# A change to a kernel

A Trainium2 kernel in Tile. Each change is traced through the code before it is run; then its result is given, and at the end why.

## The inputs

From the reference program:

~~~python
kernel_name = 'mk_adj_preln_d2_adj_512_cc55c8'
def setup_inputs(seed: int = 0):
    np.random.seed(seed)
    _w = jnp.asarray
    def _rec_inputs():
        import jax
        import jax.numpy as jnp
        _gk = jax.random.key(seed)
        x = -0.001547 + 1.001 * jax.random.normal(jax.random.fold_in(_gk, 1), (128, 128, 512), jnp.float32)
        _w = (1.0 + jnp.arange(128, dtype=jnp.float32)) ** -0.5
        _w = _w / _w.mean()
        _pij = jnp.clip(0.03125 * _w[:, None] * _w[None, :], 0.0, 1.0)
        _a = jax.random.uniform(jax.random.fold_in(_gk, 2), (128, 128)) < _pij
        _a = jnp.logical_or(_a, jnp.swapaxes(_a, -1, -2))
        _a = jnp.logical_or(_a, jnp.eye(128, dtype=bool))
        _af = _a.astype(jnp.float32)
        _af = _af * jax.random.uniform(jax.random.fold_in(_gk, 3), (128, 128), jnp.float32, 0.05, 0.237401)
        adj = _af
        return x, adj
    x, adj = _rec_inputs()
    def _L0_gnn_setup():
        import jax, jax.numpy as jnp
        import numpy as np
        key = jax.random.key(seed)
        k1, k2, k3, k4 = jax.random.split(key, 4)
        B, D, N = (4, 128, 512)
        scale = 1.0 / np.sqrt(2 * D)
        x = jax.random.normal(k1, (B, D, N), dtype=jnp.float32)
        W1 = jax.random.normal(k2, (D, D), dtype=jnp.float32) * scale
        W2 = jax.random.normal(k3, (D, D), dtype=jnp.float32) * scale
        b = jax.random.normal(k4, (D,), dtype=jnp.float32) * scale
        return {'x': x, 'W1': W1, 'W2': W2, 'b': b}
    _L0_gnn_all = _L0_gnn_setup()
    _L0_gnn_in = {k: v for k, v in _L0_gnn_all.items() if k in ('b', )}
    del _L0_gnn_all
    def _L1_gnn_setup():
        import jax, jax.numpy as jnp
        import numpy as np
        B, N, D = (4, 2048, 512)
        H, HD = (8, 64)
        key = jax.random.key(seed)
        ks = jax.random.split(key, 6)
        x = jax.random.normal(ks[0], (B, N, D), dtype=jnp.float32)
        adj = (jax.random.uniform(ks[1], (N, N)) < 0.1).astype(jnp.float32)
        adj = jnp.maximum(adj, jnp.eye(N, dtype=jnp.float32))
        s = 0.02
        Wq = jax.random.normal(ks[2], (D, H * HD), dtype=jnp.float32) * s
        Wk = jax.random.normal(ks[3], (D, H * HD), dtype=jnp.float32) * s
        Wv = jax.random.normal(ks[4], (D, H * HD), dtype=jnp.float32) * s
        bq = jnp.zeros((H * HD,), dtype=jnp.float32)
        bk = jnp.zeros((H * HD,), dtype=jnp.float32)
        bv = jnp.zeros((H * HD,), dtype=jnp.float32)
        return {'x': x, 'adj': adj, 'Wq': Wq, 'bq': bq, 'Wk': Wk, 'bk': bk, 'Wv': Wv, 'bv': bv}
    _L1_gnn_all = _L1_gnn_setup()
    _L1_gnn_in = {k: v for k, v in _L1_gnn_all.items() if k in ('Wq', 'bq', 'Wk', 'bk', 'Wv', 'bv', )}
    del _L1_gnn_all
    return {
        "x": x,
        "adj": adj,
        "L0_gnn_b": _L0_gnn_in["b"],
        "L1_gnn_Wq": _L1_gnn_in["Wq"],
        "L1_gnn_bq": _L1_gnn_in["bq"],
        "L1_gnn_Wk": _L1_gnn_in["Wk"],
        "L1_gnn_bk": _L1_gnn_in["bk"],
        "L1_gnn_Wv": _L1_gnn_in["Wv"],
        "L1_gnn_bv": _L1_gnn_in["bv"],
    }
~~~

## The kernel

This version passes the check below.

~~~python
from contextlib import ExitStack
import concourse.bass as bass
import concourse.tile as tile
from concourse import mybir
from concourse.masks import make_identity
from concourse._compat import with_exitstack
F32 = mybir.dt.float32
I32 = mybir.dt.int32
AF = mybir.ActivationFunctionType
ALU = mybir.AluOpType
AX = mybir.AxisListType
PSUM = bass.MemoryType.PSUM
P = 128
G = 4
H, HD = 8, 64
HE = HD + 1
NC = 4
Q = 32
NQ = P // Q
EPS = 1e-5
SUM_LO, SUM_HI = 1e-25, 1e25
def general(ctx, tc, x, b0_sb, bq_sb, bk_sb, bv_sb, w, W, adj_sb, adjT, ident, mhalf, out):
    nc = tc.nc
    for name in "qkv":
        nc.sync.dma_start(W[name], w[name].rearrange("(c p) f -> p c f", p=P))
    B, D, N = x.shape
    sb = ctx.enter_context(tc.tile_pool(name="gen", bufs=1))
    ps = ctx.enter_context(tc.tile_pool(name="gen_ps", bufs=1, space=PSUM))
    mask = sb.tile([P, D], F32, name="g_mask")
    nc.vector.tensor_scalar(mask, adj_sb, 0.0, -1e9, op0=ALU.is_equal, op1=ALU.mult)
    mask_h = mask.unsqueeze(1).to_broadcast([P, H, D])
    with tc.For_i(0, B) as b:
        xt = sb.tile([P, N], F32, name="g_x")
        nc.sync.dma_start(xt, x[bass.ds(b, 1)].rearrange("b p n -> p (b n)"))
        st = sb.tile([P, 6], F32, name="g_st")
        mv = sb.tile([P, 2], F32, name="g_mv")
        nc.vector.bn_stats(st, xt)
        nc.vector.bn_aggr(mv, st)
        ve = sb.tile([P, 1], F32, name="g_ve")
        nc.vector.tensor_scalar_add(ve, mv[:, 1:2], EPS)
        rstd = sb.tile([P, 1], F32, name="g_rstd")
        nc.gpsimd.tensor_tensor(rstd, ve, mhalf, op=ALU.pow)
        hn = sb.tile([P, N], F32, name="g_hn")
        nc.vector.tensor_scalar(hn, xt, mv[:, 0:1], 0.0, op0=ALU.subtract, op1=ALU.max)
        nc.scalar.activation(hn, hn, AF.Copy, scale=rstd)
        ph = ps.tile([P, NC, D], F32, name="g_ph")
        for c in range(NC):
            nc.tensor.transpose(ph[:, c, :], hn[:, c * P : (c + 1) * P], ident)
        hT = sb.tile([P, NC, D], F32, name="g_hT")
        nc.scalar.copy(hT, ph)
        pa = ps.tile([P, N], F32, name="g_pa")
        nc.tensor.matmul(pa, adjT, hn, start=True, stop=True)
        amax = sb.tile([P, 1], F32, name="g_amax")
        nc.vector.reduce_max(amax, pa, axis=AX.X)
        c_sb = sb.tile([P, 1], F32, name="g_c")
        nc.vector.tensor_scalar(c_sb, amax, b0_sb, 0.0, op0=ALU.add, op1=ALU.max)
        qkT = []
        for name, bias, scale in (("q", bq_sb, HD ** -0.5), ("k", bk_sb, 1.0)):
            t = sb.tile([P, NC, D], F32, name=f"g_{name}T")
            for f in range(NC):
                pp = ps.tile([P, D], F32, name="g_pp")
                for c in range(NC):
                    nc.tensor.matmul(
                        pp, W[name][:, c, f * P : (f + 1) * P], hT[:, c, :],
                        start=(c == 0), stop=(c == NC - 1),
                    )
                nc.vector.tensor_scalar(
                    t[:, f, :], pp, bias[:, f : f + 1], scale, op0=ALU.add, op1=ALU.mult
                )
            qkT.append(t)
        pv = ps.tile([P, N], F32, name="g_pa")
        for c in range(NC):
            nc.tensor.matmul(
                pv, hT[:, c, :], W["v"][:, c, :], start=(c == 0), stop=(c == NC - 1)
            )
        v = sb.tile([P, N], F32, name="g_v")
        nc.vector.tensor_add(v, pv, bv_sb)
        psc = ps.tile([P, 2, NC, D], F32, name="g_psc")
        for f in range(NC):
            for j in range(2):
                r = slice(j * HD, (j + 1) * HD)
                nc.tensor.matmul(
                    psc[:, j, f, :], qkT[0][r, f, :], qkT[1][r, f, :], start=True, stop=True
                )
        w = sb.tile([P, H, D], F32, name="g_w")
        nc.vector.tensor_tensor(
            w, psc.rearrange("p j f d -> p (j f) d"), mask_h, op=ALU.add
        )
        nmax = sb.tile([P, H], F32, name="g_nmax")
        nc.vector.tensor_reduce(nmax, w, axis=AX.X, op=ALU.max, negate=True)
        ssum = sb.tile([P, H], F32, name="g_ssum")
        for h in range(H):
            nc.scalar.activation(
                w[:, h, :], w[:, h, :], AF.Exp, bias=nmax[:, h : h + 1],
                accum_out=ssum[:, h : h + 1],
            )
        rs = sb.tile([P, 2, NC], F32, name="g_rs")
        nc.vector.reciprocal(rs.rearrange("p j f -> p (j f)"), ssum)
        wT = sb.tile([P, H, D], F32, name="g_wT")
        for half in range(2):
            pw = ps.tile([P, NC, D], F32, name="g_ph")
            for f in range(NC):
                nc.tensor.transpose(pw[:, f, :], w[:, half * NC + f, :], ident)
            nc.vector.tensor_copy(wT[:, half * NC : (half + 1) * NC, :], pw)
        pav = ps.tile([P, NC, 2, HD], F32, name="g_pav")
        for j in range(2):
            for f in range(NC):
                h = 2 * f + j
                nc.tensor.matmul(
                    pav[:, f, j, :], wT[:, j * NC + f, :], v[:, h * HD : (h + 1) * HD],
                    start=True, stop=True,
                )
        o = sb.tile([P, NC, 2, HD], F32, name="g_o")
        nc.vector.tensor_tensor(
            o, pav,
            rs.rearrange("p j f -> p f j").unsqueeze(3).to_broadcast([P, NC, 2, HD]),
            op=ALU.mult,
        )
        y = sb.tile([P, N], F32, name="g_y")
        nc.vector.scalar_tensor_tensor(
            y, xt, c_sb, o.rearrange("p f j d -> p (f j d)"), op0=ALU.add, op1=ALU.add
        )
        nc.sync.dma_start(out[bass.ds(b, 1)].rearrange("b p n -> p (b n)"), y)
@with_exitstack
def tile_adj_preln_d2(
    ctx: ExitStack,
    tc: tile.TileContext,
    x: bass.AP,
    adj: bass.AP,
    b0: bass.AP,
    wq: bass.AP,
    bq: bass.AP,
    wk: bass.AP,
    bk: bass.AP,
    wv: bass.AP,
    bv: bass.AP,
    out: bass.AP,
):
    nc = tc.nc
    B, D, N = x.shape
    NG = B // G
    T = G * D
    HT2 = T // 2
    const = ctx.enter_context(tc.tile_pool(name="const", bufs=1))
    adj_sb = const.tile([P, D], F32, name="adj_sb")
    W = {n: const.tile([P, NC, N], F32, name=f"w{n}_sb") for n in "qkv"}
    WS = {n: const.tile([P, 4, 2, N // 2], F32, name=f"s{n}_sb") for n in "qkv"}
    WB = {
        n: const.tile([P, 4 if n == "v" else 3, 4, P], F32, name=f"ss{n}_sb") for n in "qkv"
    }
    b0_sb = const.tile([P, 1], F32, name="b0_sb")
    bq_sb = const.tile([P, NC], F32, name="bq_sb")
    bk_sb = const.tile([P, NC], F32, name="bk_sb")
    bv_sb = const.tile([P, N], F32, name="bv_sb")
    ident = const.tile([P, P], F32, name="ident")
    mhalf = const.tile([P, 1], F32, name="mhalf")
    adjT = const.tile([P, D], F32, name="adjT")
    live = const.tile([P, D], F32, name="live")
    RS = const.tile([P, B, H], F32, name="RS")
    ones = const.tile([P, 1], F32, name="ones")
    flag = const.tile([1, 1], I32, name="flag")
    V = const.tile([P, G, H, HE], F32, name="v")
    U = const.tile([P, 3, 2, N // 2], F32, name="u")
    T7 = const.tile([P, 2, N // 2], F32, name="t7")
    def fast(ctx):
        xpool = ctx.enter_context(tc.tile_pool(name="xpool", bufs=7))
        proj = ctx.enter_context(tc.tile_pool(name="proj", bufs=2))
        one = ctx.enter_context(tc.tile_pool(name="one", bufs=1))
        work = ctx.enter_context(tc.tile_pool(name="work", bufs=4))
        stat = ctx.enter_context(tc.tile_pool(name="stat", bufs=6))
        ps = ctx.enter_context(tc.tile_pool(name="ps", bufs=1, space=PSUM))
        CNT, w_of, O = [], {}, {}
        X, HN, TB, HT, HB, H2, QT, KT, C, AMAX, WA, RSTD, NMR, PR = ({} for _ in range(14))
        def bank(k):
            return ps.tile([P, 512], F32, name=f"bk{k}")
        def x_of(b):
            return X[b // 2][:, b % 2, :]
        def load(p):
            X[p] = xpool.tile([P, 2, N], F32, name="xp")
            nc.sync.dma_start(X[p], x[2 * p : 2 * p + 2].rearrange("b p n -> p b n"))
        def load_w(eng, name, h):
            src = dict(q=wq, k=wk, v=wv)[name]
            eng.dma_start(
                W[name][:, 2 * h : 2 * h + 2, :],
                src[2 * h * P : (2 * h + 2) * P].rearrange("(c p) f -> p c f", p=P),
            )
        nc.vector.memset(mhalf, -0.5)
        nc.scalar.dma_start(adj_sb, adj)
        for p in range(2):
            X[p] = xpool.tile([P, 2, N], F32, name="xp")
        for i in range(G):
            nc.sync.dma_start(x_of(i), x[i])
        nc.scalar.activation(live[:, 0:1], mhalf, AF.Copy)
        for name in "qkv":
            for h in range(2):
                load_w(nc.sync, name, h)
        nc.gpsimd.dma_start(b0_sb, b0.rearrange("(p o) -> p o", o=1))
        nc.gpsimd.dma_start(bq_sb, bq.rearrange("(c p) -> p c", p=P), allow_slow_non_contiguous=True)
        nc.gpsimd.dma_start(bk_sb, bk.rearrange("(c p) -> p c", p=P), allow_slow_non_contiguous=True)
        nc.gpsimd.dma_start(bv_sb, bv.rearrange("(o f) -> o f", o=1).to_broadcast([P, N]))
        for p in range(2, 5):
            load(p)
        make_identity(nc, ident)
        nc.gpsimd.memset(ones, 1.0)
        nc.gpsimd.memset(V[:, :, :, HD:HE], 1.0)
        pt = bank(0)
        nc.tensor.transpose(pt[:, :D], adj_sb, ident)
        nc.scalar.copy(adjT, pt[:, :D])
        live_h = live.unsqueeze(1).to_broadcast([P, NC, D])
        def norm(m):
            g, i = divmod(m, G)
            if i == 0:
                HT[g] = proj.tile([P, G, NC, D], F32, name="hT")
                AMAX[g] = stat.tile([P, G], F32, name="amax")
                C[g] = stat.tile([P, G], F32, name="c")
            if m < G:
                if m == 0:
                    O[0] = one.tile([P, G, N], F32, name="o")
                HN[m] = O[0][:, m]
            else:
                HN[m] = work.tile([P, N], F32, name="hn", bufs=3)
            st = stat.tile([P, 6], F32, name="st")
            mv = stat.tile([P, 2], F32, name="mv")
            nc.vector.bn_stats(st, x_of(m))
            nc.vector.bn_aggr(mv, st)
            ve = stat.tile([P, 1], F32, name="ve")
            nc.vector.tensor_scalar_add(ve, mv[:, 1:2], EPS)
            rstd = RSTD[m] = stat.tile([P, 1], F32, name="rstd")
            nc.gpsimd.tensor_tensor(rstd, ve, mhalf, op=ALU.pow)
            nmr = NMR[m] = stat.tile([P, 1], F32, name="nmr")
            nc.gpsimd.tensor_scalar(nmr, mv[:, 0:1], rstd, -1.0, op0=ALU.mult, op1=ALU.mult)
        def norm_act(m):
            HN[m] = work.tile([P, N], F32, name="hn", bufs=3)
            neg = stat.tile([P, 1], F32, name="neg", bufs=2)
            sq = stat.tile([P, 1], F32, name="sq", bufs=2)
            nc.scalar.activation(HN[m], x_of(m), AF.Copy, scale=-1.0 / N, accum_out=neg)
            nc.scalar.activation(HN[m], x_of(m), AF.Square, bias=neg, accum_out=sq)
            ve = stat.tile([P, 1], F32, name="ve")
            nc.gpsimd.tensor_scalar(ve, sq, 1.0 / N, EPS, op0=ALU.mult, op1=ALU.add)
            rstd = RSTD[m] = stat.tile([P, 1], F32, name="rstd")
            nc.gpsimd.tensor_tensor(rstd, ve, mhalf, op=ALU.pow)
            nmr = NMR[m] = stat.tile([P, 1], F32, name="nmr")
            nc.gpsimd.tensor_tensor(nmr, neg, rstd, op=ALU.mult)
        def norm_end(m, bv=True):
            nc.scalar.activation(HN[m], x_of(m), AF.Relu, scale=RSTD[m], bias=NMR[m])
            if m >= G and bv:
                add_bv(m)
        def add_bv(m):
            x_m = x_of(m)
            nc.gpsimd.tensor_tensor(x_m, x_m, bv_sb, op=ALU.add)
        def blocks(m):
            g, i = divmod(m, G)
            if i % 2 == 0:
                TB[g] = proj.tile([P, NQ, 2, NC, Q], F32, name="tb")
            nc.vector.transpose(
                TB[g][:, :, i % 2], HN[m].rearrange("p (c q n) -> p q c n", c=NC, q=NQ)
            )
        def move(m):
            g, i = divmod(m, G)
            if i % 2 == 1:
                for a in range(NQ):
                    for q in range(NQ):
                        nc.sync.dma_start(
                            HT[g][q * Q : (q + 1) * Q, i - 1 : i + 1, :, a * Q : (a + 1) * Q],
                            TB[g][a * Q : (a + 1) * Q, q],
                        )
        def transposes(m):
            g, i = divmod(m, G)
            ph = bank(3 + i % 2).rearrange("p (c d) -> p c d", c=NC)
            for c in range(NC):
                nc.tensor.transpose(ph[:, c], HN[m][:, c * P : (c + 1) * P], ident)
            nc.scalar.copy(HT[g][:, i], ph)
        def adjacency(m):
            g, i = divmod(m, G)
            pa = bank(7 if g > 0 else 5 + i % 2)
            nc.tensor.matmul(pa, adjT, HN[m], start=True, stop=True)
            nc.vector.reduce_max(AMAX[g][:, i : i + 1], pa, axis=AX.X)
            if i == G - 1:
                nc.vector.tensor_scalar(C[g], AMAX[g], b0_sb, 0.0, op0=ALU.add, op1=ALU.max)
        def h_quarters(g):
            if g in HB:
                return
            t = HT[g]
            t1 = t[:, 2:4, 0:2]
            if g == 0:
                t1 = one.tile([P, 4, D], F32, name="h23").rearrange("p (t c) d -> p t c d", t=2)
            HB[g] = dict(
                t1=t1,
                b11=t[:, 0:2, 0:2], b12=t[:, 2:4, 0:2], b21=t[:, 0:2, 2:4], b22=t[:, 2:4, 2:4]
            )
        def h_sum(g, k):
            o, a, b = ("t3 b22 b12", "t1 b12 b11", "t2 b22 t1", "t4 b21 t2")[k].split()
            h_quarters(g)
            if o != "t1":
                HB[g][o] = one.tile([P, 2, 2, D], F32, name=f"hs{k}")
            nc.vector.tensor_sub(HB[g][o], HB[g][a], HB[g][b])
        def h_blocks(g, k):
            h_quarters(g)
            b = HB[g]["t4 b22 b21 t1 t3".split()[k]].rearrange("p t c d -> p c t d")
            t = one.tile([P, 4, D], F32, name=f"h2{k}")
            H2[g, k] = [t[:, e] for e in range(4)]
            for o, x, y in (
                (t[:, 0:2], b[:, :, 1], b[:, 0]),
                (t[:, 2], b[:, 1, 1], t[:, 0]),
                (t[:, 3], b[:, 1, 0], t[:, 2]),
            ):
                nc.gpsimd.tensor_tensor(o, x, y, op=ALU.subtract)
        def w_blocks(n, k):
            if k < 3:
                return [WB[n][:, k, e] for e in range(4)]
            if k == 3:
                a = WA[n]["a21"]
                return [a[:, e // 2, e % 2 * P : (e % 2 + 1) * P] for e in range(4)]
            if n == "v":
                return [WB[n][:, 3, e] for e in range(4)]
            return [WA[n][a][:, 0, P : 2 * P] for a in "a22 s4 a12 s1".split()]
        def weight_blocks(eng, n, ks=(3, 2, 0, 1, 4)):
            for k in ks:
                a = WA[n]["a22 s4 a12 s1 s3".split()[k]].rearrange("p c (o f) -> p o c f", o=2)
                s = w_blocks(n, k)
                for o, x, op, y in (
                    (s[0], a[:, 1, 0], ALU.add, a[:, 1, 1]),
                    (s[2], s[0], ALU.subtract, a[:, 0, 0]),
                    (s[1], a[:, 0, 0], ALU.subtract, a[:, 1, 0]),
                    (s[3], a[:, 0, 1], ALU.subtract, s[2]),
                ):
                    eng.tensor_tensor(o, x, y, op=op)
        def weight_sum(eng, n, k):
            if k == 0:
                w = W[n]
                WA[n] = dict(
                    a11=w[:, 0:2, 0:HT2], a21=w[:, 0:2, HT2:N],
                    a12=w[:, 2:4, 0:HT2], a22=w[:, 2:4, HT2:N],
                    **{f"s{j + 1}": WS[n][:, j] for j in range(4)},
                )
            o, a, op, b = ("s1 a21 + a22", "s2 s1 - a11", "s3 a11 - a21", "s4 a12 - s2")[k].split()
            eng.tensor_tensor(
                WA[n][o], WA[n][a], WA[n][b], op=ALU.add if op == "+" else ALU.subtract
            )
        def weight_sums(eng, n):
            for k in range(4):
                weight_sum(eng, n, k)
        class Products:
            def __init__(self, g, n):
                self.g, self.n = g, n
                self.run, self.five = {}, {}
                self.k0 = 3 if n == "q" else 0
                if n == "q":
                    QT[g] = one.tile([P, NC, T], F32, name="qT")
                elif n == "k":
                    KT[g] = one.tile([P, NC, T], F32, name="kT")
                o_t = "(o d) -> p {} o t d" if n == "v" else "(t d) -> p {} o t d"
                r = "t" if n == "v" else "o"
                self.bk = lambda x: x.rearrange(f"p {r} " + o_t.format(""), d=D)
            def dst(self, f, t):
                if self.n == "v":
                    return V[:, 2 * t : 2 * t + 2, 4 * f : 4 * f + 4, 0:HD]
                o = (QT if self.n == "q" else KT)[self.g]
                return o[:, 2 * f : 2 * f + 2, t * HT2 : (t + 1) * HT2]
            def view(self, ap):
                return ap.rearrange("p r (h d) -> p r h d", d=HD) if self.n == "v" else ap
            def mm(self, bank, a, b, first=False, parts=range(4)):
                a, b = WA[self.n][a], HB[self.g][b]
                for i in parts:
                    r, c = divmod(i, 2)
                    if self.n == "v":
                        lhs, rhs = b[:, r, c], a[:, c]
                    else:
                        lhs, rhs = a[:, c, r * P : (r + 1) * P], b[:, :, c]
                    nc.tensor.matmul(
                        bank[:, r, :], lhs, rhs, start=first and i == 0, stop=i == 3,
                        skip_group_check=True,
                    )
            def bank(self, k):
                return bank(self.k0 + k).rearrange("p (r n) -> p r n", r=2)
            def biased(self, out, bank, f):
                if self.n == "v":
                    nc.scalar.copy(out, self.view(bank))
                    return
                bias = bq_sb if self.n == "q" else bk_sb
                for r in range(2):
                    nc.scalar.activation(
                        out[:, r], bank[:, r], AF.Identity,
                        bias=bias[:, 2 * f + r : 2 * f + r + 1],
                    )
            def more(self, to, what):
                nc.vector.tensor_tensor(to, to, what, op=ALU.add)
            def p1(self):
                self.a = self.bank(0)
                self.mm(self.a, "a11", "b11", True)
                self.u = U
                nc.scalar.copy(self.u[:, 0], self.a)
                if self.n == "v":
                    nc.scalar.copy(self.u[:, 1], self.a)
                else:
                    self.biased(self.u[:, 1], self.a, 1)
            def add_pf(self, out, bank, f):
                if self.n == "v":
                    nc.vector.tensor_tensor(out, bank, self.u[:, 0], op=ALU.add)
                    return
                bias = bq_sb if self.n == "q" else bk_sb
                for r in range(2):
                    nc.vector.scalar_tensor_tensor(
                        out[:, r], bank[:, r], bias[:, 2 * f + r : 2 * f + r + 1],
                        self.u[:, 0, r], op0=ALU.add, op1=ALU.add,
                    )
            def add(self, out, bank, more):
                nc.vector.tensor_tensor(out, self.view(bank), self.view(more), op=ALU.add)
            def p6a(self, parts=range(4)):
                if 0 in parts:
                    self.b = self.bank(1)
                self.mm(self.b, "s2", "t2", True, parts)
            def end6(self):
                self.add_pf(self.u[:, 2], self.b, 0)
            def p6(self):
                self.p6a()
                self.end6()
            def p2(self):
                self.mm(self.a, "a12", "b21")
                self.end2()
            def end2(self):
                self.biased(self.dst(0, 0), self.a, 0)
            def p7(self):
                self.mm(self.b, "s3", "t3")
                self.end7()
            def end7(self):
                self.add_pf(self.u[:, 0], self.b, 1)
            def p5(self):
                self.c = self.bank(2)
                self.mm(self.c, "s1", "t1", True)
                self.end5()
            def end5(self):
                self.add(self.dst(1, 1), self.c, self.u[:, 0])
            def p4(self):
                self.mm(self.b, "a22", "t4")
                self.end4()
            def end4(self):
                self.add(self.dst(1, 0), self.b, self.u[:, 1])
            def p3(self):
                self.mm(self.c, "s4", "b22")
                self.end3()
            def end3(self):
                self.add(self.dst(0, 1), self.c, self.u[:, 2])
            def parts_of(self, k):
                i = {4: 0, 3: 1, 2: 2, 5: 3, 7: 4}[k]
                a = WA[self.n]["a22 s4 a12 s1 s3".split()[i]].rearrange("p c (o f) -> p o c f", o=2)
                b = HB[self.g]["t4 b22 b21 t1 t3".split()[i]].rearrange("p t c d -> p c t d")
                return a, b, w_blocks(self.n, i), H2[self.g, i]
            def block_mm(self, out, w, h, start=False):
                lhs, rhs = (h, w) if self.n == "v" else (w, h)
                nc.tensor.matmul(out, lhs, rhs, start=start, stop=True, skip_group_check=True)
            def inner(self, k):
                x = self.bk({5: self.c, 3: self.c, 7: self.b, 4: self.b, 2: self.a}[k])
                a, b, s, t = self.parts_of(k)
                self.block_mm(x[:, 0, 0], a[:, 0, 1], b[:, 1, 0])
                self.block_mm(x[:, 0, 1], s[3], b[:, 1, 1])
                self.block_mm(x[:, 1, 0], a[:, 1, 1], t[3])
            def sums(self, k):
                if k == 5:
                    self.c = self.bank(2)
                    return self.scr[:, 1, 0], self.bk(self.c)[:, 1, 1]
                if k in (3, 4):
                    return self.scr[:, 0, 4 - k], self.scr[:, 1, 4 - k]
                i = {2: (2, 5), 7: (0, 3)}[k][self.n != "q"]
                x = bank(i)
                return x[:, 0:D], x[:, D : 2 * D]
            def first(self, k, start=False):
                if k == 5:
                    self.scr = bank(6).rearrange("p (m k d) -> p m k d", m=2, k=2)
                a, b, s, t = self.parts_of(k)
                self.run[k], self.five[k] = self.sums(k)
                self.block_mm(self.run[k], a[:, 0, 0], b[:, 0, 0], start)
                self.block_mm(self.five[k], s[0], t[0], k == 5)
            def sixth(self, k):
                a, b, s, t = self.parts_of(k)
                self.block_mm(self.run[k], s[2], t[2])
            def seventh(self, k):
                a, b, s, t = self.parts_of(k)
                self.block_mm(self.run[k], s[1], t[1])
            def more(self, to, what):
                while len(what.shape) < len(to.shape):
                    what = what.unsqueeze(1)
                nc.vector.tensor_tensor(to, to, what.to_broadcast(to.shape), op=ALU.add)
            def to(self, k, o, t):
                o_t = "(o d) -> p {} o t d" if self.n == "v" else "(t d) -> p {} o t d"
                r = "t" if self.n == "v" else "o"
                if k == 2:
                    d = self.dst(0, 0)
                    if self.n == "v":
                        return d.rearrange("p t (o h) d -> p o t h d", o=2)[:, o, t]
                    return d.rearrange("p o (t d) -> p o t d", t=2)[:, o, t]
                if k == 5:
                    return self.bk(self.u[:, 0])[:, o, t]
                if k == 7:
                    return self.t[:, o, t]
                u = self.u[:, 1:3]
                return u.rearrange(f"p k {r} " + o_t.format("k"), d=D)[:, :, o, t]
            def add_blocks(self, k, o, t, m):
                if k == 4:
                    what = self.scr[:, 1 if m == 5 else 0]
                    for i in range(2):
                        for j in range(2):
                            if (o == i or o == slice(0, 2)) and (t == j or t == slice(0, 2)):
                                to = self.to(4, i, j)
                                nc.vector.tensor_tensor(to, to, what, op=ALU.add)
                    return
                what = self.five[k] if m == 5 else self.run[k]
                if self.n == "v" and k == 2:
                    what = what.rearrange("p (h d) -> p h d", d=HD)
                self.more(self.to(k, o, t), what)
            def first_to(self, k):
                if k == 7:
                    self.t = self.bk(T7)
                    nc.scalar.copy(self.t[:, 0, 0], self.run[7])
                    nc.scalar.copy(self.t[:, :, 1], self.five[7].unsqueeze(1).to_broadcast([P, 2, D]))
                    return
                self.add_blocks(k, 0, 0, 1)
                if k == 5:
                    self.add_blocks(k, 0, 1, 5)
                else:
                    self.add_blocks(k, slice(0, 2), 1, 5)
            def sixth_to(self, k):
                self.add_blocks(k, 0, 1, 6)
            def terms7(self, i):
                u = self.u[:, i]
                nc.gpsimd.tensor_tensor(u, u, T7, op=ALU.add)
            def seventh_to(self, k):
                if k == 7:
                    nc.scalar.copy(self.t[:, 1, 0], self.run[7])
                    self.add_blocks(7, 1, 1, 7)
                    return
                self.add_blocks(k, 1, slice(0, 2), 7)
        def steps(p, tail):
            t = tail + [lambda: None] * 8
            return [
                [t[0], p.p1],
                [call(p.first, 5, True), call(p.first_to, 5), t[1], call(p.p6a, (0,)), call(p.first, 7, True), call(p.first_to, 7), call(p.p6a, (1,)), call(p.sixth, 5),
                 call(p.sixth_to, 5), call(p.p6a, (2,)), call(p.seventh, 5), call(p.seventh_to, 5),
                 call(p.sixth, 7), call(p.sixth_to, 7), call(p.p6a, (3,)), p.end6],
                [call(p.first, 2, True), call(p.seventh, 7), call(p.seventh_to, 7), call(p.terms7, 0), call(p.inner, 2), p.end2,
                 call(p.first, 4, True), call(p.first, 3), call(p.first_to, 2), call(p.first_to, 4), call(p.terms7, 1)],
                [call(p.inner, 7), p.end7, call(p.inner, 5)],
                [call(p.sixth, 2), call(p.sixth_to, 2), call(p.sixth, 4), call(p.sixth, 3), call(p.sixth_to, 4), p.end5],
                [call(p.inner, 4), call(p.seventh, 2), call(p.seventh_to, 2), call(p.inner, 3),
                 call(p.seventh, 4), call(p.seventh, 3), call(p.seventh_to, 4)],
            ]
        def later(p):
            return [p.end4, p.end3]
        def call(m, *a):
            return lambda: m(*a)
        def plain_q(t, f):
            if t == 0 and f == 0:
                QT[0] = one.tile([P, NC, T], F32, name="qT")
            h = HT[0][:, 2 * t : 2 * t + 2]
            pq = bank(2 * t + f).rearrange("p (r n) -> p r n", r=2)
            for r in range(2):
                for c in range(NC):
                    nc.tensor.matmul(
                        pq[:, r, :], W["q"][:, c, (2 * f + r) * P : (2 * f + r + 1) * P],
                        h[:, :, c], start=r == 0 and c == 0, stop=r == 1 and c == NC - 1,
                        skip_group_check=True,
                    )
            for r in range(2):
                k = 2 * f + r
                nc.scalar.activation(
                    QT[0][:, k, t * HT2 : (t + 1) * HT2], pq[:, r], AF.Identity,
                    bias=bq_sb[:, k : k + 1],
                )
        def spare_tile():
            t = proj.tile([P, NQ, 2, NC, Q], F32, name="tb")
            return t.rearrange("p a i c r -> p (a i c r)")
        def scores(g):
            for i in range(G):
                psc = [bank(2 * i + j).rearrange("p (f d) -> p f d", f=NC) for j in range(2)]
                for f in range(NC):
                    for j in range(2):
                        r = slice(j * HD, (j + 1) * HD)
                        nc.tensor.matmul(
                            psc[j][:, f, :],
                            KT[g][r, f, i * D : (i + 1) * D],
                            QT[g][r, f, i * D : (i + 1) * D],
                            start=True, stop=True,
                        )
                w = w_of[g * G + i] = work.tile([P, 2, NC, D], F32, name="w")
                for j in range(2):
                    nc.scalar.activation(w[:, j], psc[j], AF.Exp, scale=HD ** -0.5)
        def mask(eng, b, j):
            w = w_of[b]
            eng.tensor_tensor(w[:, j], w[:, j], live_h, op=ALU.mult)
        def apply(g, n_last=G):
            o = O[g] = one.tile([P, G, N], F32, name="o")
            parts = []
            for i in range(G):
                b = g * G + i
                w = w_of.pop(b)
                if i % n_last == 0:
                    last = bank(7 if i == 0 else 0)
                main = bank(3 + i)
                for h in range(H):
                    pav, c = (main, h * HE) if h < H - 1 else (last, i % n_last * HE)
                    for k in range(2):
                        r = slice(k * HD, (k + 1) * HD)
                        nc.tensor.matmul(
                            pav[r, c : c + HE], w[:, h % 2, h // 2, r], V[:, i, h, :],
                            start=True, stop=True,
                        )
                parts.append((
                    main[:, 0 : 7 * HE].rearrange("p (h e) -> p h e", e=HE),
                    RS[:, b, 0:7],
                    o[:, i, 0 : 7 * HD].rearrange("p (h d) -> p h d", d=HD),
                ))
                if i % n_last == n_last - 1:
                    i0 = i + 1 - n_last
                    parts.append((
                        last[:, 0 : n_last * HE].rearrange("p (i e) -> p i e", e=HE),
                        RS[:, b + 1 - n_last : b + 1, 7],
                        o[:, i0 : i + 1, 7 * HD : N],
                    ))
            for po, rs, oo in parts:
                nc.vector.reciprocal(rs, po[:, :, HD])
                nc.vector.tensor_tensor(
                    oo, po[:, :, 0:HD],
                    rs.unsqueeze(2).to_broadcast([P, rs.shape[1], HD]), op=ALU.mult,
                )
        def add_c(b):
            x_b = x_of(b)
            nc.scalar.activation(x_b, x_b, AF.Identity, bias=C[b // G][:, b % G : b % G + 1])
        def residual(b, eng=nc.vector):
            y = O[b // G][:, b % G]
            eng.tensor_tensor(y, x_of(b), y, op=ALU.add)
            nc.sync.dma_start(out[b], y)
        def count(b0, b1):
            r = RS[:, b0:b1].rearrange("p b h -> p (b h)")
            ok = (spare_tile() if b0 == 0 else live)[:, 0 : (b1 - b0) * H]
            cnt = const.tile([P, 1], F32, name=f"cnt{len(CNT)}")
            CNT.append(cnt)
            nc.vector.tensor_single_scalar(ok, r, SUM_LO, op=ALU.is_ge)
            nc.vector.scalar_tensor_tensor(
                ok, r, SUM_HI, ok, op0=ALU.is_le, op1=ALU.mult, accum_out=cnt
            )
        def next_norms(m):
            return {
                1: [(norm_end, m, False)], 3: [(norm_end, m + 1, False)],
                4: [(adjacency, m)],
                6: [(blocks, m)], 7: [(norm_act, m + 2)], 8: [(norm_end, m + 2, False)],
                9: [(adjacency, m + 1)], 10: [(blocks, m + 1), (move, m + 1)], 11: [(add_bv, m)], 13: [(norm_act, m + 3)],
                14: [(norm_end, m + 3, False), (add_bv, m + 1)], 15: [(add_bv, m + 2), (add_bv, m + 3)],
                16: [(adjacency, m + 2)],
            }
        with tc.manual_schedule():
            for m in range(G):
                norm(m)
                if m < 2:
                    norm_end(m)
            transposes(0)
            transposes(1)
            norm_end(2)
            norm_end(3)
            nc.vector.tensor_single_scalar(live, adjT, 0.0, op=ALU.not_equal)
            adjacency(0)
            adjacency(1)
            transposes(2)
            transposes(3)
            weight_sums(nc.gpsimd, "v")
            plain_q(0, 0)
            weight_sums(nc.vector, "k")
            for k in range(4):
                h_sum(0, k)
            adjacency(2)
            norm(G)
            norm_end(G)
            plain_q(0, 1)
            norm(G + 1)
            norm_end(G + 1)
            adjacency(3)
            plain_q(1, 0)
            blocks(G)
            blocks(G + 1)
            move(G + 1)
            plain_q(1, 1)
            k = Products(0, "k")
            more = {
                0: [(adjacency, G), (norm, G + 2), (norm_end, G + 2)],
                1: [(norm, G + 3), (norm_end, G + 3), (blocks, G + 2)],
                2: [(adjacency, G + 1)], 3: [(blocks, G + 3), (move, G + 3)],
                4: [(adjacency, G + 2)], 5: [(adjacency, G + 3)],
            }
            for s, p in enumerate((k.p1, k.p6, k.p2, k.p7, k.p5, k.p4, k.p3)):
                p()
                for f, m in more.get(s, ()):
                    f(m)
            weight_sums(nc.gpsimd, "q")
            weight_blocks(nc.gpsimd, "q")
            for g in range(NG):
                b = g * G
                if g > 0:
                    apply(g - 1)
                scores(g)
                part, tail = [], []
                for p in [Products(g, "v")] + [Products(g + 1, n) for n in "qk" if g + 1 < NG]:
                    if p.n == "v" and g in (0, NG - 1):
                        part += [
                            [p.p1], [p.p6], [p.p2], [p.p7], [p.p5], [p.p4, p.p3],
                        ]
                        continue
                    part += steps(p, tail)
                    tail = later(p)
                    if p.n == "k":
                        part[-1] += tail
                        tail = []
                todo = {s: [] for s in range(len(part))}
                def add(s, *what):
                    todo[s].append(what)
                m = b + 2 * G
                if g + 1 < NG:
                    if g > 0:
                        blocks(m - 2)
                        blocks(m - 1)
                        move(m - 1)
                        for i in range(G):
                            residual(b - G + i, nc.gpsimd)
                    if m < B:
                        norm(m)
                        norm(m + 1)
                    else:
                        count(0, b)
                    if 0 < g < NG - 1:
                        add(0, adjacency, m - 1)
                    for k, s in enumerate((3, 4, 4, 5)):
                        add(s, h_sum, g + 1, k)
                    for k, s in ((3, 4), (4, 4), (2, 5), (1, 5), (0, 5)):
                        add(s, h_blocks, g + 1, k)
                    if g + 2 < NG:
                        for s, l in next_norms(m).items():
                            for what in l:
                                add(s, *what)
                    for k, s in enumerate((8, 8, 9, 9, 10, 10, 14, 14)):
                        add(s, mask, nc.gpsimd, b + k // 2, k % 2)
                    if g + 2 < NG:
                        add(0, load, 2 * g + 5)
                    if g + 3 < NG:
                        add(8, load, 2 * g + 6)
                else:
                    for k, s in enumerate((0, 0, 0, 0, 2, 2, 3, 4)):
                        add(s, mask, nc.vector, b + k // 2, k % 2)
                    for i, s in enumerate((0, 0, 0, 1)):
                        add(s, residual, b - G + i)
                for i in range(G):
                    add((2, 5, 9, 15)[i] if g + 1 < NG else i + 1, add_c, b + i)
                if g == 0:
                    for s, k in enumerate((3, 2, 0, 1, 4)):
                        add(s, weight_blocks, nc.vector, "k", (k,))
                    add(4, weight_blocks, nc.gpsimd, "v", (3, 2))
                    add(15, weight_blocks, nc.gpsimd, "v", (0, 1, 4))
                    for i in range(G):
                        add(15, add_bv, i)
                for s, ps_ in enumerate(part):
                    for p in ps_:
                        p()
                    for f, *args in todo[s]:
                        f(*args)
            g = NG - 1
            apply(g, 2)
            count(B - 2 * G, B)
            for i in range(G):
                residual(g * G + i, nc.gpsimd if i < 2 else nc.vector)
            pc = bank(1)
            for k in range(2):
                nc.tensor.matmul(pc[0:1, 0:1], CNT[k], ones, start=k == 0, stop=k == 1)
            nc.scalar.copy(flag, pc[0:1, 0:1])
    with ExitStack() as c:
        fast(c)
    n_ok = nc.values_load(flag[0:1, 0:1])
    with tc.If(n_ok != B * D * H):
        with ExitStack() as c:
            w = dict(q=wq, k=wk, v=wv)
            general(c, tc, x, b0_sb, bq_sb, bk_sb, bv_sb, w, W, adj_sb, adjT, ident, mhalf, out)
_INS = [
    "x", "adj", "L0_gnn_b", "L1_gnn_Wq", "L1_gnn_bq", "L1_gnn_Wk", "L1_gnn_bk",
    "L1_gnn_Wv", "L1_gnn_bv",
]
_OUTS = [((128, 128, 512), "float32")]
def kernel(**inputs):
    import numpy as _np
    import concourse.bacc as _bacc
    import concourse.tile as _tile
    from concourse import mybir as _mybir
    from concourse.bass_utils import run_bass_kernel_spmd as _run
    nc = _bacc.Bacc("TRN2", target_bir_lowering=False, num_devices=1)
    arrays, args = {}, []
    for name in _INS:
        a = _np.ascontiguousarray(inputs[name])
        arrays[f"in_{name}_dram"] = a
        args.append(nc.dram_tensor(f"in_{name}_dram", a.shape, _mybir.dt.from_np(a.dtype), kind="ExternalInput").ap())
    for i, (shape, dtype) in enumerate(_OUTS):
        dt = _mybir.dt.from_np(_np.dtype(dtype))
        args.append(nc.dram_tensor(f"out_{i}_dram", shape, dt, kind="ExternalOutput").ap())
    with _tile.TileContext(nc) as tc:
        tile_adj_preln_d2(tc, *args)
    r = _run(nc, [arrays], core_ids=[0])
    got = tuple(r.results[0][f"out_{i}_dram"] for i in range(len(_OUTS)))
    return got[0]
~~~

## The check

Each version is built for the chip and then run in the instruction-level simulator with its race detector on. The run must end, and the outputs must be finite and agree with the reference within bounds. A version can fail by a data race, a semaphore race, a deadlock, NaN or inf, wrong values, a read of memory that it has not written, or a refusal by the build. The simulator fills memory that was never written with NaN and refuses most reads of bytes that still belong to an earlier tile. Tile gives a tile its slot at its first write; tiles of one tag take their slots in the order in which the code first writes them, while other ready work may be reordered; a deadlock over slots is found when the kernel is built. The race detector takes semaphore waits and drains, with what follows from them, as order. Queue order serves between TensorE's matmuls and transposes, except in the row-tile case below; on another engine it does not order a compute instruction's write after an earlier compute instruction's read, whatever the distance. It also counts as data races, when nothing orders them, two engines on one PSUM bank and 32-partition quadrant, reads included; two matmuls from different row tiles of one tiling mode into one bank and quadrant; and two Pool instructions in which different Q7 cores both read or both write the same 16 partitions, the cores being counted from each operand's start partition. A wait on an engine's compute instruction covers its earlier compute instructions. Most reads of SBUF or PSUM bytes last written under another tensor's name are refused, padding included.

## Change 1, to the kernel above

~~~diff
--- before.py
+++ after.py
@@ -270,13 +270,18 @@
             for c in range(NC):
                 nc.tensor.transpose(ph[:, c], HN[m][:, c * P : (c + 1) * P], ident)
             nc.scalar.copy(HT[g][:, i], ph)
-        def adjacency(m):
+        PA = {}
+        def product(m):
+            PA[m] = bank(7 if m >= G else 5 + m % 2)
+            nc.tensor.matmul(PA[m], adjT, HN[m], start=True, stop=True)
+        def maximum(m):
             g, i = divmod(m, G)
-            pa = bank(7 if g > 0 else 5 + i % 2)
-            nc.tensor.matmul(pa, adjT, HN[m], start=True, stop=True)
-            nc.vector.reduce_max(AMAX[g][:, i : i + 1], pa, axis=AX.X)
+            nc.vector.reduce_max(AMAX[g][:, i : i + 1], PA[m], axis=AX.X)
             if i == G - 1:
                 nc.vector.tensor_scalar(C[g], AMAX[g], b0_sb, 0.0, op0=ALU.add, op1=ALU.max)
+        def adjacency(m):
+            product(m)
+            maximum(m)
         def h_quarters(g):
             if g in HB:
                 return
@@ -294,16 +299,19 @@
             if o != "t1":
                 HB[g][o] = one.tile([P, 2, 2, D], F32, name=f"hs{k}")
             nc.vector.tensor_sub(HB[g][o], HB[g][a], HB[g][b])
-        def h_blocks(g, k):
+        def h_blocks(g, k, parts=range(3)):
             h_quarters(g)
             b = HB[g]["t4 b22 b21 t1 t3".split()[k]].rearrange("p t c d -> p c t d")
-            t = one.tile([P, 4, D], F32, name=f"h2{k}")
-            H2[g, k] = [t[:, e] for e in range(4)]
-            for o, x, y in (
+            if 0 in parts:
+                H2[g, k] = one.tile([P, 4, D], F32, name=f"h2{k}")
+            t = H2[g, k]
+            sums = (
                 (t[:, 0:2], b[:, :, 1], b[:, 0]),
                 (t[:, 2], b[:, 1, 1], t[:, 0]),
                 (t[:, 3], b[:, 1, 0], t[:, 2]),
-            ):
+            )
+            for i in parts:
+                o, x, y = sums[i]
                 nc.gpsimd.tensor_tensor(o, x, y, op=ALU.subtract)
         def w_blocks(n, k):
             if k < 3:
@@ -454,7 +462,7 @@
                 a, b, s, t = self.parts_of(k)
                 self.block_mm(x[:, 0, 0], a[:, 0, 1], b[:, 1, 0])
                 self.block_mm(x[:, 0, 1], s[3], b[:, 1, 1])
-                self.block_mm(x[:, 1, 0], a[:, 1, 1], t[3])
+                self.block_mm(x[:, 1, 0], a[:, 1, 1], t[:, 3])
             def sums(self, k):
                 if k == 5:
                     self.c = self.bank(2)
@@ -464,19 +472,25 @@
                 i = {2: (2, 5), 7: (0, 3)}[k][self.n != "q"]
                 x = bank(i)
                 return x[:, 0:D], x[:, D : 2 * D]
-            def first(self, k, start=False):
+            def first(self, k, start=False, m=None):
                 if k == 5:
                     self.scr = bank(6).rearrange("p (m k d) -> p m k d", m=2, k=2)
                 a, b, s, t = self.parts_of(k)
                 self.run[k], self.five[k] = self.sums(k)
-                self.block_mm(self.run[k], a[:, 0, 0], b[:, 0, 0], start)
-                self.block_mm(self.five[k], s[0], t[0], k == 5)
+                if m != 1:
+                    self.block_mm(self.run[k], a[:, 0, 0], b[:, 0, 0], start)
+                if m != 0:
+                    self.block_mm(self.five[k], s[0], t[:, 0], k == 5)
+            def first43(self):
+                for m in range(2):
+                    for k in (4, 3):
+                        self.first(k, k == 4 and m == 0, m)
             def sixth(self, k):
                 a, b, s, t = self.parts_of(k)
-                self.block_mm(self.run[k], s[2], t[2])
+                self.block_mm(self.run[k], s[2], t[:, 2])
             def seventh(self, k):
                 a, b, s, t = self.parts_of(k)
-                self.block_mm(self.run[k], s[1], t[1])
+                self.block_mm(self.run[k], s[1], t[:, 1])
             def more(self, to, what):
                 while len(what.shape) < len(to.shape):
                     what = what.unsqueeze(1)
@@ -530,22 +544,24 @@
                     self.add_blocks(7, 1, 1, 7)
                     return
                 self.add_blocks(k, 1, slice(0, 2), 7)
-        def steps(p, tail):
+        def steps(p, tail, mid):
             t = tail + [lambda: None] * 8
             return [
                 [t[0], p.p1],
-                [call(p.first, 5, True), call(p.first_to, 5), t[1], call(p.p6a, (0,)), call(p.first, 7, True), call(p.first_to, 7), call(p.p6a, (1,)), call(p.sixth, 5),
-                 call(p.sixth_to, 5), call(p.p6a, (2,)), call(p.seventh, 5), call(p.seventh_to, 5),
-                 call(p.sixth, 7), call(p.sixth_to, 7), call(p.p6a, (3,)), p.end6],
-                [call(p.first, 2, True), call(p.seventh, 7), call(p.seventh_to, 7), call(p.terms7, 0), call(p.inner, 2), p.end2,
-                 call(p.first, 4, True), call(p.first, 3), call(p.first_to, 2), call(p.first_to, 4), call(p.terms7, 1)],
-                [call(p.inner, 7), p.end7, call(p.inner, 5)],
-                [call(p.sixth, 2), call(p.sixth_to, 2), call(p.sixth, 4), call(p.sixth, 3), call(p.sixth_to, 4), p.end5],
-                [call(p.inner, 4), call(p.seventh, 2), call(p.seventh_to, 2), call(p.inner, 3),
-                 call(p.seventh, 4), call(p.seventh, 3), call(p.seventh_to, 4)],
+                [call(p.first, 5, True), call(p.first_to, 5), t[1], call(p.p6a, (0,)),
+                 call(p.first, 7, True), call(p.first_to, 7), call(p.p6a, (1, 2)),
+                 call(p.sixth, 5), call(p.sixth_to, 5), call(p.sixth, 7), call(p.sixth_to, 7),
+                 call(p.p6a, (3,)), call(p.seventh, 5), call(p.seventh_to, 5), p.end6],
+                [call(p.first, 2, True), call(p.seventh, 7), call(p.seventh_to, 7), call(p.terms7, 0), mid,
+                 call(p.inner, 2), p.end2, call(p.inner, 5), call(p.first43), call(p.first_to, 2),
+                 call(p.first_to, 4), call(p.terms7, 1)],
+                [call(p.inner, 7), p.end7, p.end5],
+                [call(p.sixth, 2), call(p.sixth_to, 2), call(p.sixth, 4), call(p.sixth, 3), call(p.sixth_to, 4)],
+                [call(p.inner, 4), call(p.inner, 3), call(p.seventh, 2), call(p.seventh, 4),
+                 call(p.seventh, 3), call(p.seventh_to, 2), call(p.seventh_to, 4), p.end4],
             ]
         def later(p):
-            return [p.end4, p.end3]
+            return [lambda: None, p.end3]
         def call(m, *a):
             return lambda: m(*a)
         def plain_q(t, f):
@@ -640,12 +656,13 @@
             )
         def next_norms(m):
             return {
-                1: [(norm_end, m, False)], 3: [(norm_end, m + 1, False)],
-                4: [(adjacency, m)],
-                6: [(blocks, m)], 7: [(norm_act, m + 2)], 8: [(norm_end, m + 2, False)],
-                9: [(adjacency, m + 1)], 10: [(blocks, m + 1), (move, m + 1)], 11: [(add_bv, m)], 13: [(norm_act, m + 3)],
-                14: [(norm_end, m + 3, False), (add_bv, m + 1)], 15: [(add_bv, m + 2), (add_bv, m + 3)],
-                16: [(adjacency, m + 2)],
+                1: [(norm_end, m, False)], 4: [(norm_end, m + 1, False)],
+                3: [(product, m)], 5: [(maximum, m)],
+                8: [(norm_act, m + 2)],
+                9: [(product, m + 1)], 10: [(blocks, m), (norm_end, m + 2, False), (norm_act, m + 3)], 11: [(blocks, m + 1), (move, m + 1), (maximum, m + 1)],
+                13: [(norm_end, m + 3, False), (blocks, m + 2)], 14: [],
+                15: [(add_bv, m + i) for i in range(4)] + [(product, m + 2)],
+                16: [(maximum, m + 2), (blocks, m + 3), (move, m + 3)],
             }
         with tc.manual_schedule():
             for m in range(G):
@@ -703,7 +720,12 @@
                             [p.p1], [p.p6], [p.p2], [p.p7], [p.p5], [p.p4, p.p3],
                         ]
                         continue
-                    part += steps(p, tail)
+                    mid = lambda: None
+                    if p.n == "q":
+                        mid = lambda: [
+                            h_blocks(g + 1, k, (i,)) for k, i in ((2, 1), (1, 1), (0, 2), (1, 2))
+                        ]
+                    part += steps(p, tail, mid)
                     tail = later(p)
                     if p.n == "k":
                         part[-1] += tail
@@ -714,9 +736,6 @@
                 m = b + 2 * G
                 if g + 1 < NG:
                     if g > 0:
-                        blocks(m - 2)
-                        blocks(m - 1)
-                        move(m - 1)
                         for i in range(G):
                             residual(b - G + i, nc.gpsimd)
                     if m < B:
@@ -728,13 +747,16 @@
                         add(0, adjacency, m - 1)
                     for k, s in enumerate((3, 4, 4, 5)):
                         add(s, h_sum, g + 1, k)
-                    for k, s in ((3, 4), (4, 4), (2, 5), (1, 5), (0, 5)):
-                        add(s, h_blocks, g + 1, k)
+                    for s, k, *i in (
+                        (4, 3, 0), (4, 4, 0), (4, 3, 1), (4, 4, 1), (5, 2, 0), (5, 0, 0), (5, 1, 0),
+                        (5, 2, 2), (5, 3, 2), (5, 4, 2), (5, 0, 1),
+                    ):
+                        add(s, h_blocks, g + 1, k, i)
                     if g + 2 < NG:
                         for s, l in next_norms(m).items():
                             for what in l:
                                 add(s, *what)
-                    for k, s in enumerate((8, 8, 9, 9, 10, 10, 14, 14)):
+                    for k, s in enumerate((8, 8, 9, 9, 10, 14, 14, 14)):
                         add(s, mask, nc.gpsimd, b + k // 2, k % 2)
                     if g + 2 < NG:
                         add(0, load, 2 * g + 5)
~~~

### Trace

1. The diff in order.
 - `adjacency` is split into `product` (bank 7, or 5/6 for m < 4) and `maximum` (AMAX, C), with the PSUM tile kept in `PA`.
 - `h_blocks` gains `parts`. `H2[g, k]` becomes the whole tile `h2{k}` of pool `one`, allocated when part 0 is asked for.
 - `inner`, `first`, `sixth` and `seventh` index that tile as `t[:, e]`.
 - `first` gains `m`, and `first43` interleaves the products for k = 4 and 3 (bank 6).
 - `steps` is reordered and takes `mid`; `end5` moves after `end7`; `end4` moves from `later` to the last step.
 - `next_norms` moves norms, blocks, moves and add_bv (tags `hn`, `tb`, `hT`).
 - The main loop defines `mid` for "q", drops three block/move calls at group start, lists h_blocks parts individually, and moves one mask from step 10 to 14.

2. `product`/`maximum`. Does another bank-7 tile get its first write between them? For g = 0, m = 8: `product(8)` at step 3, `maximum(8)` at 5; `product(9)` at 9, `maximum(9)` at 11; `product(10)` at 15, `maximum(10)` at 16; `adjacency(11)` at step 0 of g = 1. `apply(0)` takes bank 7 at the head of g = 1, after step 16. The products use k0 + 0..2, so banks 0 to 5, plus bank 6. Each PA tile is read before the next tile of its tag is written, so the bank order closes. `bank(7 if m >= G ...)` equals the old `g > 0`.

3. HN slots, tag `hn`, bufs 3. HN[8] and HN[9] are written by `norm_end` at steps 1 and 4, HN[10] by `norm_act` at 8, and HN[11] by `norm_act` at 10. HN[11] takes HN[8]'s slot. HN[8]'s readers are `product(8)` at 3 and `blocks(8)`, which stands first in the step-10 list, before `norm_act(m + 3)`. HN[10] takes the slot of HN[7], whose last readers are `blocks(7)` in the opening section and `adjacency(7)`, placed there too for g = 0. In a middle group, the earlier group's last `adjacency` is at step 0 and its `blocks` at 16, both before step 8. No cycle here.

4. `tb` and `hT`. Blocks m and m+1 come at steps 10 and 11 with their move at 11; blocks m+2 at 13 and m+3 at 16, then move. `TB[g]` is reallocated when i is even, and each `move` follows its two `blocks`. The deleted group-start calls `blocks(m - 2)`, `blocks(m - 1)`, `move(m - 1)` named the previous group's m+2 and m+3, which now run at 13 and 16. None is lost, since they were guarded by `g + 1 < NG` with g > 0, and the new ones by `g + 2 < NG`: for g = 1..30 the old calls covered groups 2..31, and for g = 0..29 the new ones cover groups 2..31.

5. `first43`. The order is run[4], run[3], five[4], five[3] into `scr[:, 0, 0]`, `scr[:, 0, 1]`, `scr[:, 1, 0]`, `scr[:, 1, 1]`. Only the first has `start=True`, clearing bank 6's bits; the other three find clear bits and overwrite, as the Trainium skill's PSUM page states for groups on disjoint columns. The earlier content, run[5] in `scr[:, 1, 0]`, is read by `seventh_to(5)` in the step before. Closed.

6. The reordered sums. `end5` needs `u[:, 0]` after P7: `p.end7` stands directly before it. `inner(5)` into `self.c` now precedes `end7`, and nothing else enters `self.c` until `inner(3)`, or `p5` blocks already there. `end4` follows `inner(4)` in the last step; its operand `u[:, 1]` has had `terms7(1)`, `first_to(4)`, `sixth_to(4)` and `seventh_to(4)` before it. `end3` stays as `t[1]` of the next product, whose `self.c` is in the other of banks 2 and 5. These close.

7. The `mid` lambda reads `g` late. It is called within the same iteration, so `g + 1` is right. `mid` sits in the third list of "q". For g = 0, "v" gives steps 0..5 and "q" 6..11, so `mid` runs inside step 8.

8. h_blocks order. The parts depend on each other: part 0 writes `t[:, 0:2]`; part 1 is `(t[:, 2], b[:, 1, 1], t[:, 0])`; part 2 is `(t[:, 3], b[:, 1, 0], t[:, 2])`. Part 2 therefore reads what part 1 writes. Is part 1 before part 2 for every k?
 - k = 3: (4,3,0), (4,3,1), (5,3,2). Good.
 - k = 4: (4,4,0), (4,4,1), (5,4,2). Good.
 - k = 0: (5,0,0), (5,0,1), then `mid` (0, 2). Good.
 - k = 1: (5,1,0), then `mid` (1, 1) and (1, 2). Good.
 - k = 2: (5,2,0), then (5,2,2), then `mid` (2, 1) at step 8. Part 2 precedes part 1.

9. Could the unpacking give another meaning? `for s, k, *i in` turns `(5, 2, 2)` into s = 5, k = 2, i = [2]; `add(s, h_blocks, g + 1, k, i)` queues `h_blocks(1, 2, [2])`. There `0 in parts` is false, so `t = H2[1, 2]`, the tile `h22` made by `(5, 2, 0)`, and `sums[2]` is executed: `nc.gpsimd.tensor_tensor(t[:, 3], b[:, 1, 0], t[:, 2], op=ALU.subtract)`.

10. Has anyone written `t[:, 2]` of `h22` by then? At g = 0 this is the first tile of tag `h22`. Its only earlier instruction is part 0, covering `t[:, 0:2]`, columns 0..255 of 512. No other `h_blocks` call on `h22` precedes it: the opening section calls only `h_sum(0, k)`, and `weight_blocks` writes WB and WA. `one` has been open since the start alongside the other pools, so no earlier pool's bytes are reused. Could dependencies draw part 1 forward? Dependencies follow the code order, where the read comes first; part 1 would be held behind this read as a later write. The 128 columns read are therefore unwritten on every schedule.

11. Consequence. The Pool instruction takes never-written bytes, filled with NaN. `t[:, 3]` would carry that to `inner(2)` of "q" (`a[:, 1, 1], t[:, 3]`), and on into QT. In later groups the same read would meet `h22` bytes that belong to the earlier group's tile, as `one` has bufs=1.

12. Weighing. Bank use, HN slots, moves and the reordered accumulations close. The fault in steps 8 to 10 is certain, in the first trip of the main loop, step 5. The root is a read of memory the version has not written; a NaN report is the near alternative, because the fill is NaN. The forecast is a failure by an unwritten read of `h22`'s third block.

Verdict before the run: it reads memory that it has not written, or goes out of bounds (chance of passing: 3 in 100).

### Result

The version read memory that it had not written, or went out of bounds.

~~~text
RuntimeError: Attempt to read data for sbuf tensor h22_623 (id: 121) accessed memory that's uninitialized
~~~

## Why change 1 failed

Another version passed the same check. Against the failing version:

~~~diff
--- before.py
+++ after.py
@@ -477,10 +477,12 @@
                     self.scr = bank(6).rearrange("p (m k d) -> p m k d", m=2, k=2)
                 a, b, s, t = self.parts_of(k)
                 self.run[k], self.five[k] = self.sums(k)
+                if k == 5:
+                    self.block_mm(self.five[k], s[0], t[:, 0], True)
                 if m != 1:
                     self.block_mm(self.run[k], a[:, 0, 0], b[:, 0, 0], start)
-                if m != 0:
-                    self.block_mm(self.five[k], s[0], t[:, 0], k == 5)
+                if m != 0 and k != 5:
+                    self.block_mm(self.five[k], s[0], t[:, 0])
             def first43(self):
                 for m in range(2):
                     for k in (4, 3):
@@ -661,7 +663,7 @@
                 8: [(norm_act, m + 2)],
                 9: [(product, m + 1)], 10: [(blocks, m), (norm_end, m + 2, False), (norm_act, m + 3)], 11: [(blocks, m + 1), (move, m + 1), (maximum, m + 1)],
                 13: [(norm_end, m + 3, False), (blocks, m + 2)], 14: [],
-                15: [(add_bv, m + i) for i in range(4)] + [(product, m + 2)],
+                15: [(product, m + 2)] + [(add_bv, m + i) for i in range(4)],
                 16: [(maximum, m + 2), (blocks, m + 3), (move, m + 3)],
             }
         with tc.manual_schedule():
@@ -723,7 +725,7 @@
                     mid = lambda: None
                     if p.n == "q":
                         mid = lambda: [
-                            h_blocks(g + 1, k, (i,)) for k, i in ((2, 1), (1, 1), (0, 2), (1, 2))
+                            h_blocks(g + 1, k, (i,)) for k, i in ((0, 1), (1, 1), (0, 2), (1, 2))
                         ]
                     part += steps(p, tail, mid)
                     tail = later(p)
@@ -748,8 +750,8 @@
                     for k, s in enumerate((3, 4, 4, 5)):
                         add(s, h_sum, g + 1, k)
                     for s, k, *i in (
-                        (4, 3, 0), (4, 4, 0), (4, 3, 1), (4, 4, 1), (5, 2, 0), (5, 0, 0), (5, 1, 0),
-                        (5, 2, 2), (5, 3, 2), (5, 4, 2), (5, 0, 1),
+                        (4, 3, 0), (4, 4, 0), (4, 3, 1), (4, 4, 1), (5, 2, 0), (5, 2, 1), (5, 2, 2),
+                        (5, 0, 0), (5, 1, 0), (5, 3, 2), (5, 4, 2),
                     ):
                         add(s, h_blocks, g + 1, k, i)
                     if g + 2 < NG:
~~~

`h_blocks` builds one tile `h2{k}` in three parts. Part 0 writes `t[:, 0:2]`, part 1 writes `t[:, 2]`, and part 2 computes `(t[:, 3], b[:, 1, 0], t[:, 2])`. For k = 2 the failing order is `(5, 2, 0)`, then `(5, 2, 2)`, with part 1 left to `(2, 1)` in `mid`, at step 8. In the first group only 256 of the 512 columns of `h22` are written when part 2 reads columns 256 to 383. The message names `h22`; the reading instruction is likely this Pool subtract, the only early reader of `t[:, 2]`.

The deciding rule comes from the code: part 2's second operand is part 1's output. The message adds that uninitialized reads are refused. In the passing kernel one loop issued the three subtractions in order.

The repair issues `(5, 2, 0), (5, 2, 1), (5, 2, 2)` and gives `mid` `(0, 1)` before `(0, 2)`. That is a cure: the value is computed before its use. A chip would be harmed as well (not run): the subtract takes stale bytes, and `inner(2)` of "q" multiplies `t[:, 3]` into QT.

The trace in hindsight. The cause was the real one. Steps 8 to 10 decided it: k = 2 is the only k whose part 2 precedes part 1, and nothing else had written `t[:, 2]` of `h22`. Step 6 is false for one product: "`end3` stays as `t[1]` of the next product" holds for "v" outside the first and last groups and for "q", but "k" takes `part[-1] += tail`, so its `end3` runs in its own last step. The result settles step 12's doubt between a NaN report and a refused read. Step 11's account of later groups was not reached by the run.

To carry over. When a helper with chained sub-steps is split so that callers schedule the parts, list the resulting order for every index, across all the lists that queue them, and check each part's input against the part that writes it.
